# A change to a kernel

A Trainium2 kernel in raw Bass. Each change is traced through the code before it is run; then its result is given, and at the end why.

## The inputs

The reference program's inputs, by name, type and shape:

~~~text
x: float32 [2, 256, 96, 96]
L0_conv_w_a: float32 [9, 256, 3, 3]
L0_conv_w_b: float32 [9, 256, 3, 3]
L0_conv_w_c: float32 [9, 256, 3, 3]
L0_conv_w_d: float32 [9, 256, 3, 3]
L0_conv_w_proj: float32 [256, 1280, 1, 1]
L0_conv_b_proj: float32 [256]
L0_conv_gn_gamma: float32 [256]
L0_conv_gn_beta: float32 [256]
L0_ffn_router_w: float32 [8, 256]
L0_ffn_w1: float32 [8, 256, 256]
L0_ffn_b1: float32 [8, 256]
L0_ffn_w2: float32 [8, 256, 256]
L0_ffn_b2: float32 [8, 256]
~~~

## The kernel

This version passes the check below. Parts that the changes do not touch are left out, as marked.

~~~python
from contextlib import ExitStack
import numpy as np
import concourse.bass as bass
from concourse import mybir
ALU = mybir.AluOpType
ACT = mybir.ActivationFunctionType
AX = mybir.AxisListType
F32 = mybir.dt.float32
F32R = mybir.dt.float32r
F16 = mybir.dt.float16
I32 = mybir.dt.int32
ds = bass.ds
IMAGES, C, H, W = 2, 256, 96, 96
CC = C // 128
PIX = H * W
TOKENS = IMAGES * PIX
DILS = (1, 4, 8, 12)
NB = len(DILS)
PAD = max(DILS)
RT = 48
BANKS = 4
TAPS = 9
GCOL = 3 * NB * 3 * TAPS
FCOL = NB * TAPS
R = 4
T = R * W
GROUPS = H // R
# ... lines 28 to 31 left out
GN_GROUPS = 32
XPAD = 4
XROWS16, XCOLS16 = H + 2 * XPAD, W + 2
CLASSES = 16
UNITS1 = 16
STEPS = UNITS1 + 3 * CLASSES
HALF = 288
# ... lines 39 to 41 left out
E = 8
TC = 384
TT = TC // 128
# ... lines 45 to 48 left out
ITILES = PIX // 128
HELD = 3
BT = 2
BLOCKS = ITILES // BT
RX = 3
RY = 2
TOP = 2
S = 256
# ... lines 57 to 71 left out
def at(start, n, step=1):
    return slice(start, start + (n - 1) * step + 1, step)
# ... lines 74 to 123 left out
    same = (g[:, None] == g[None, :]).astype(np.float32) / (C // GN_GROUPS)
# ... lines 125 to 139 left out
def build(nc, a):
    with ExitStack() as ctx:
        def sbuf(on, name, shape, dt=F32):
            return on.enter_context(nc.sbuf_tensor(name, shape, dt))
        def psum(on, name, shape, dt=F32):
            return on.enter_context(nc.psum_tensor(name, shape, dt))
        def sem(name):
            return ctx.enter_context(nc.semaphore(name))
# ... lines 148 to 155 left out
        x_dram = a["x"].rearrange("m (cc p) h w -> m p cc (h w)", p=128)
        out_dram = a["out"].rearrange("m (cc p) h w -> m p cc (h w)", p=128)
# ... lines 158 to 168 stand in the diff
        before = sbuf(ctx, "before", [128, 2, 128], F16)
# ... lines 170 to 174 left out
        router_sum = sbuf(ctx, "router_sum", [128, E])
# ... lines 176 to 192 left out
        with ExitStack() as r1:
# ... lines 194 to 207 left out
            r_either = sbuf(r1, "r_either", [128, TP + 1, E], F16)
# ... lines 209 to 211 left out
        with ExitStack() as r1:
            taps = sbuf(r1, "taps", [W, RT, NB, 3, TAPS])
            f_low = sbuf(r1, "f_low", [W, 2, R2 * FCOL])
# ... lines 215 to 233 stand in the diff
        with ExitStack() as r1:
            tables0 = Tables(r1, "tables0")
        with ExitStack() as r1:
# ... lines 237 to 251 left out
        y_acc = sbuf(conv, "y_acc", [128, CC, PIX])
# ... lines 253 to 311 left out
        x_loaded = sems("x_loaded0 x_loaded1")
        rows_stored = sems("rows_stored0 rows_stored1")
        tok_ready, mv_done, std_done, rstd_done, nmr_done = sems(
            "tok_ready mv_done std_done rstd_done nmr_done")
        xn_done, rows_hi_done, rows_done, ch_ready, xc_hi_done, xc_done = sems(
            "xn_done rows_hi_done rows_done ch_ready xc_hi_done xc_done")
        product_ready, product_kept, taps_centre, taps_near, taps_added = sems(
            "product_ready product_kept taps_centre taps_near taps_added")
        c_consts_in, shift_loaded = sems("c_consts_in shift_loaded")
        f_taken, f_max, f_dve, f_sub, f_exp, f_hi_done, f_split, ft_copied = sems(
            "f_taken f_max f_dve f_sub f_exp f_hi_done f_split ft_copied")
        band_ready, band_hi_done, band_done = sems("band_ready band_hi_done band_done")
        out_ready, cat_hi_done, cat_done, proj_done, y_added = sems(
            "out_ready cat_hi_done cat_done proj_done y_added")
# ... lines 326 to 328 left out
        gn_dve, gn_act, gn_pe = sems("gn_dve gn_act gn_pe")
# ... lines 330 to 335 left out
        rs_ready, rs_done = sems("rs_ready rs_done")
# ... lines 337 to 367 left out
        UNSCALE = 1.0 / (SCALE * SCALE)
        def after(eng, signal, count):
            if count > 0:
                eng.wait_ge(signal, count)
# ... lines 372 to 419 left out
        def unit(s):
            if s <= UNITS1:
                return 4 * s
            n, b = divmod(s - UNITS1, 3)
            return 4 * UNITS1 + 14 * n + 4 * b
# ... lines 425 to 430 left out
        class Schedule:
            def __init__(self, ticks, relu_from, add_from):
                self.ticks = ticks[:SLOTS]
                turn = lambda first, late: {self.ticks[2 * b + first] + late: b for b in range(BLOCKS) if 2 * b + first >= 0}
                self.relu, self.add = turn(*relu_from), turn(*add_from)
# ... lines 436 to 439 left out
                return self.ticks[TP * p + TP - 1] + 6 + 2 * (h * TT + TT - 1)
# ... lines 441 to 446 stand in the diff
            return r * SLOTS_KEPT + sum(i < ITILES or ranked_in(i) is not None for i in range(k))
        SLOTS_KEPT = sum(i < ITILES or ranked_in(i) is not None for i in range(SLOTS))
# ... lines 449 to 455 stand in the diff
            return 16 * sum(1 if early(k) else 2 for k in range(g % OB, g + 1, OB))
# ... lines 457 to 463 left out
        Y_UNITS = UNITS1 + CLASSES
# ... lines 465 to 528 left out
        def _(sp):
# ... lines 530 to 539 left out
            for m in range(IMAGES):
                enter(sp, m * (2 * N_ENG) + N_ENG)
                def fill_rest(i):
                    r, e = divmod(i, E)
                    first = r * XBLOCK + E * CAP + e * S
                    sp.dma_start(xs_dram[first:first + S], a["k_fill"][r, E + e]).then_inc(filled, 16)
                def store_rows(k):
                    sp.wait_ge(rows_done, m * GROUPS + k + 1)
                    dst = rows_dram[m, XPAD + k * R:XPAD + (k + 1) * R, 1:1 + W].rearrange("r x c -> x r c")
                    sp.dma_start(dst, rows_st[:, k % 2].rearrange("p r z c -> p r (z c)")).then_inc(rows_stored[k % 2], 16)
# ... lines 550 to 556 stand in the diff
                    if m == 0 and 3 <= k < 3 + len(later):
# ... lines 558 to 569 left out
                for u in range(2):
                    sp.wait_ge(rows_stored[u], 16 * (m + 1) * (GROUPS // 2))
# ... lines 572 to 587 left out
                def store_residual(g):
                    sp.wait_ge(r_resd, TT * (g + 1))
                    half = g % 2 * TT
                    sp.dma_start(res_dram[g], r_res[:, half:half + TT].rearrange("p k c -> p (k c)")).then_inc(r_stored[g % 2], 16)
# ... lines 592 to 594 left out
                for s in range(STEPS):
# ... lines 596 to 600 left out
                    behind = s - UNITS1 - 18
# ... lines 602 to 607 stand in the diff
            while kept < 2 * CPAIRS:
                store_residual(kept)
                kept += 1
            for n in range((STEPS - UNITS1 - 18 + 1) // 2, 18):
# ... lines 612 to 658 left out
        @block.tensor
# ... lines 660 to 670 stand in the diff
                for c in range(CC):
                    pe.transpose(ps_k[:, c * 128:(c + 1) * 128], r_x[:, j % RX, c, k * 128:(k + 1) * 128], ident[:])
                for c in range(CC):
                    mm = pe.matmul(ps_k[:, 256 + t % TP * E:256 + (t % TP + 1) * E], r_x[:, j % RX, c, k * 128:(k + 1) * 128],
                                   router[:, c], start=c == 0, stop=c == CC - 1)
                mm.then_inc(r_tok, 1)
# ... lines 677 to 688 left out
            def routing(r, u):
                k = plans[r].slot.get(u)
                if k is not None:
                    after(pe, r_kept, slots_before(r, k))
# ... lines 693 to 696 left out
            for m in range(IMAGES):
                enter(pe, m * (2 * N_ENG) + N_ENG)
# ... lines 699 to 723 stand in the diff
                                              xn[:, k % 2, r, c * 128:(c + 1) * 128], ident[0:W, 0:W])
                    mm.then_inc(ch_ready, 1)
                def tap_products(k, r):
                    pe.wait_ge(xc_done, N + k + 1)
                    n = unit_at["tap", m, k, r]
                    wait_free(pe, n)
                    for c in range(CC):
                        mm = three_passes(pe, ps_a[0:W, n % BANKS, 0:GCOL],
                                          [z[:, k % 2, c, r * W:(r + 1) * W] for z in (xc_hi, xc_lo)],
                                          [wg[:, p, c] for p in range(2)], c == 0, c == CC - 1)
                    mm.then_inc(product_ready, 1)
                def own_products(k, o):
# ... lines 736 to 739 left out
                    for c in range(CC):
                        mm = three_passes(pe, ps_a[:, n % BANKS, 0:T],
# ... lines 742 to 744 left out
                def logits(b):
# ... lines 746 to 750 left out
                    for d in range(NB):
                        for i, j in enumerate((0, 2)):
                            mm = pe.matmul(out[:, :, d, :], shift[:, 2 * d + i], taps[:, row:row + R2, d, j, :],
                                           start=d == 0 and i == 0, stop=d == NB - 1 and i == 1, skip_group_check=True)
                    mm.then_inc(product_ready, 1)
                def turn_filters(b, h):
# ... lines 757 to 761 left out
                    for r in range(R2 // 2):
                        mm = pe.transpose(ps_ft[0:2 * FCOL, n % BANKS, r * W:(r + 1) * W],
                                          f16[:, h * (R2 // 2) + r].rearrange("p a f -> p (a f)"), ident16[:])
                    mm.then_inc(product_ready, 1)
                def late_products(k):
                    more = k + 1 < GROUPS
                    for o in range(CC):
# ... lines 769 to 772 left out
                        if more and turned_in(k + 1) is not None:
# ... lines 774 to 780 stand in the diff
                    if m == 0 and k == 0:
# ... lines 782 to 791 stand in the diff
                for o in range(CC):
                    own_products(GROUPS - 1, o)
# ... lines 794 to 838 left out
                def branch(s, c, j):
# ... lines 840 to 847 left out
                    for i in range(3 if b == 3 else 4):
# ... lines 849 to 864 left out
                        for k, (z, q) in enumerate(((0, 0), (0, 1), (1, 0))):
                            mm = pe.matmul(out, ring[:, (2 * p + z) * C + c * 128:(2 * p + z) * C + (c + 1) * 128],
                                           band_of[:, q, p * 72:(p + 1) * 72], start=k == 0, stop=k == 2)
                    mm.then_inc(out_ready, 1)
                def project(s, o, half):
# ... lines 870 to 874 left out
                    for c in range(CC):
                        mm = three_passes(pe, ps_y[:, o, half, 0:HALF],
# ... lines 877 to 879 left out
                    mm.then_inc(proj_done, 1)
                band(0, 0)
                band(0, 1)
                for s in range(STEPS):
                    if s + 1 < STEPS:
                        band(s + 1, 0)
                    for n in range(CC * parts(s)):
                        branch(s, n // parts(s), n % parts(s))
                        if m:
                            routing(0, unit(s) + n)
                        if s and n in (1, 3):
                            project(s - 1, n // 2, 0)
# ... lines 892 to 897 stand in the diff
                    leave(pe)
            def turn_in(n):
                u, x = n % 2, n % EX
                pe.wait_ge(e_loaded[x], 16 * (n // EX + 1))
                for j in range(S // 128):
                    for c in range(CC):
                        mm = pe.transpose(ps_x[:, u, c, j * 128:(j + 1) * 128], e_x[:, x, j, c * 128:(c + 1) * 128],
                                          ident[:])
                mm.then_inc(e_turned, 1)
            def first_product(n):
# ... lines 908 to 910 left out
                for f in range(CC):
                    for c in range(CC):
                        mm = three_passes(pe, ps_1[:, u, f], [w1_now[:, u, p, c, f * 128:(f + 1) * 128] for p in range(2)],
                                          [z[:, u, c] for z in (e_hi, e_lo)], c == 0, c == CC - 1)
                mm.then_inc(e_first, 1)
            def second_product(n):
# ... lines 917 to 921 left out
                for j in range(S // 128):
                    for f in range(CC):
                        mm = three_passes(pe, ps_2[:, u, j], [z[:, u, f, j * 128:(j + 1) * 128] for z in (h_hi, h_lo)],
# ... lines 925 to 927 left out
            def turn_out(g):
# ... lines 929 to 931 left out
                for k in range(TT):
                    for c in range(CC):
                        mm = pe.transpose(ps_t[:, u, c, k * 128:(k + 1) * 128],
                                          o_sum[:, g % 2, k, c * 128:(c + 1) * 128], ident[:])
                mm.then_inc(o_turned, 1)
            turn_in(0)
            turn_in(1)
            pe.wait_ge(y_added, 4 * IMAGES * Y_UNITS)
            for n in range(STREAM):
                first_product(n)
                routing(1, 4 * n)
                if n + 2 < STREAM:
# ... lines 944 to 950 stand in the diff
                    pe.wait_ge(r_kept, slots_before(2, 0))
# ... lines 952 to 963 left out
        def _(act):
# ... lines 965 to 968 left out
            def weights_hi(n):
# ... lines 970 to 972 left out
                elif n == 1:
                    act.wait_ge(wp_loaded, 16)
                    act.activation(flat(wp_own[:, 0]), wp_stage[:, 0:own], ACT.Copy).then_inc(w_hi_done, 1)
# ... lines 976 to 983 stand in the diff
                after(act, r_tok, BT * (j - RX + 1))
                after(act, r_x1, j - RY + 1)
                act.dma_start(r_x[:, j % RX], x_dram[r, :, :, here]).then_inc(r_loaded[j % RX], 16)
                act.dma_start(r_y[:, j % RY], y_dram[r, :, :, here]).then_inc(r_loaded[j % RX], 16)
            def relu_block(j):
                r = j // BLOCKS
                act.wait_ge(r_loaded[j % RX], 32 * (j // RX + 1))
                for c in range(CC):
                    last = act.activation(r_y[:, j % RY, c], r_y[:, j % RY, c], ACT.Relu,
                                          bias=gn_bias[:, r, c:c + 1], scale=gn_scale[:, r, c:c + 1])
                last.then_inc(r_relu, 1)
            def keep_slot(r, k):
                p = r * CPAIRS + k // TP
                if k < ITILES:
# ... lines 998 to 1002 left out
                    last = act.activation(r_ln[:, p % HELD, k % TP, 0:C], ps_k[:, 0:C], ACT.Copy)
                    if k % TP == TP - 1:
                        after(act, r_read, p - 1)
                        last = act.activation(r_raw[:, p % 2], ps_k[:, 256:256 + TP * E], ACT.Copy)
# ... lines 1007 to 1017 left out
            def residual(p, i):
# ... lines 1019 to 1022 left out
                act.activation(r_res[:, i], r_ln[:, p % HELD, i, 0:C], ACT.Identity,
                               bias=r_nmr[:, p % 2, i:i + 1], scale=r_more[:, p % 2, i:i + 1]).then_inc(r_resd, 1)
            def norm_tile(p, i):
                act.activation(r_ln[:, p % HELD, i, 0:C], r_ln[:, p % HELD, i, 0:C], ACT.Identity,
                               bias=r_nmr[:, p % 2, i:i + 1], scale=r_rstd[:, p % 2, i:i + 1]).then_inc(r_lnd, 1)
# ... lines 1028 to 1047 left out
                        norm_tile(r * CPAIRS + p, i)
# ... lines 1049 to 1067 stand in the diff
                    act.wait_ge(product_ready, n + 1)
                    act.activation(g_rows[:, k % 2, r].rearrange("p i b k -> p (i b k)"),
                                   ps_a[0:W, n % BANKS, 0:GCOL], ACT.Copy).then_inc(product_kept, 1)
                def keep_own(k, o):
# ... lines 1072 to 1078 left out
                    act.activation(y_acc[:, o, k * T:(k + 1) * T], ps_a[:, n % BANKS, 0:T], ACT.Identity,
                                   bias=gn_par[:, 0, o:o + 1]).then_inc(product_kept, 1)
# ... lines 1081 to 1089 left out
                def step(k):
                    turned = turned_in(k)
                    act.wait_ge(ch_ready, N + k + 1)
                    act.activation(xc_hi[:, k % 2], ps_ch[:, :, 0:T], ACT.Copy).then_inc(xc_hi_done, 1)
# ... lines 1094 to 1107 stand in the diff
                            keep_filters(turned, 1)
                    keep_products(k, 0)
                    keep_products(k, 1)
# ... lines 1111 to 1125 stand in the diff
                        act.dma_start(filt_t[2 * FCOL:KF], a["k_codes"]).then_inc(c_consts_in, 16)
                keep_products(GROUPS - 1, 2)
                keep_products(GROUPS - 1, 3)
                for o in range(CC):
                    keep_own(GROUPS - 1, o)
# ... lines 1131 to 1144 left out
                def cat(s, c, j):
                    n = unit(s) + c * parts(s) + j
                    act.wait_ge(out_ready, m * UNITS + n + 1)
                    act.activation(cat_pixels(cat_hi[:, s % 2, c], s, j), out_pixels(ps_o[:, n % 2], s), ACT.Copy,
                                   scale=UNSCALE).then_inc(cat_hi_done, 1)
# ... lines 1150 to 1153 left out
                def weights_split(i, z):
                    if z == 0:
                        act.wait_ge(ws_loaded[i % 2], 16 * (i // 2 + 1))
                        after(act, ws_stored[i % 2], 16 * (i // 2))
                    act.activation(ws_out[:, i % 2, z, 0], ws_in[:, i % 2, z], ACT.Copy).then_inc(ws_hi, 1)
                def store_weights(i):
                    act.wait_ge(ws_lo, 2 * (i + 1))
# ... lines 1161 to 1177 stand in the diff
                    if s + 1 < STEPS:
                        band_hi(s + 1, 0)
                    for n in range(CC * parts(s)):
                        cat(s, n // parts(s), n % parts(s))
                        if n == 1 and s + 1 < STEPS:
# ... lines 1183 to 1188 left out
                            load_block(RY)
# ... lines 1190 to 1195 stand in the diff
            act.dma_start(w1[:, 0:EARLY_W].rearrange("p e z c -> p (e z c)").bitcast(F32),
                          w_dram[0, :, 0:EARLY_W].rearrange("p e z c -> p (e z c)")).then_inc(w_loaded_1, 16)
            act.wait_ge(proj_done, 4 * IMAGES * STEPS)
# ... lines 1199 to 1204 left out
            def hidden(n):
# ... lines 1206 to 1208 left out
                for f in range(CC):
                    last = act.activation(e_act[:, u, f], ps_1[:, u, f], ACT.Gelu, bias=b1_of[:, r, f, i:i + 1])
# ... lines 1211 to 1260 left out
            for n in range(STREAM):
                if n in (0, ETILES):
                    act.wait_ge(b1_steps, 5 * (n // ETILES + 1))
                hidden(n)
# ... lines 1265 to 1271 stand in the diff
                    load_block(BLOCKS + RY)
# ... lines 1273 to 1298 left out
        def _(dve):
            dve.memset(eps[:, 0:1], LN1_EPS)
            dve.memset(eps[:, 1:2], LN2_EPS)
            dve.memset(eps[:, 2:3], GN_EPS)
# ... lines 1303 to 1305 left out
            def weights_lo(n):
                stage = (wg_stage[:], wp_stage[:, 0:own], wp_stage[:, own:5 * own])[n]
# ... lines 1308 to 1334 stand in the diff
            def moments(r, k):
                t = r * ITILES + k
                p, i = divmod(t, TP)
                dve.wait_ge(r_kept, slots_before(r, k + 1))
                after(dve, r_moment, t)
                dve.bn_stats(r_stats[:], r_ln[:, p % HELD, i, 0:C]).then_inc(r_stat, 1)
                dve.wait_ge(r_stat, t + 1)
                dve.bn_aggr(r_mv[:, p % 2, i], r_stats[:]).then_inc(r_moment, 1)
            def deviations(p):
                dve.wait_ge(r_dev, p + 1)
                after(dve, r_lnd, TP * (p - 1))
                dve.reciprocal(r_rstd[:, p % 2], r_std[:]).then_inc(r_rst, 1)
# ... lines 1347 to 1485 left out
            def routing(r, u):
# ... lines 1487 to 1507 left out
                for part in range(3):
                    p = plan.pair_rank.get(u - 2 - part)
                    if p is not None:
                        place(r, p, part)
                for part in range(5):
                    if plan.pair_rank.get(u - 4 - 2 * part) == CPAIRS - 1:
                        tables(r, part)
            for m in range(IMAGES):
                enter(dve, m * (2 * N_ENG) + N_ENG)
# ... lines 1517 to 1541 stand in the diff
                    n, u, done = unit_at["logits", m, b], b % 2, m * BATCHES + b
                    row = (b * R2 + PAD) % RT
                    dve.wait_ge(product_ready, n + 1)
                    dve.tensor_tensor(rows(f_low[:, u]), rows(ps_a[0:W, n % BANKS, 0:R2 * FCOL]), taps[:, row:row + R2, :, 1, :],
                                      ALU.add).then_inc(f_taken, 1)
# ... lines 1547 to 1549 left out
                    dve.tensor_tensor(nine(f_low[:, u]), nine(f_low[:, u]), fred[:, 2 * u].unsqueeze(2).broadcast_to([W, R2 * NB, TAPS]),
                                      ALU.subtract).then_inc(f_sub, 1)
                def weights(b):
# ... lines 1553 to 1555 left out
                    dve.tensor_reduce(fred[:, 1], nine(f_low[:, b % 2]), AX.X, ALU.add).then_inc(f_dve, 1)
                    dve.wait_ge(f_dve, base + 1)
                    dve.reciprocal(fred[:, 3], fred[:, 1]).then_inc(f_dve, 1)
                    dve.wait_ge(f_dve, base + 2)
                    dve.scalar_tensor_tensor(out=nine(f_low[:, b % 2]), in0=nine(f_low[:, b % 2]), scalar=SCALE,
                                             in1=fred[:, 3].unsqueeze(2).broadcast_to([W, R2 * NB, TAPS]),
                                             op0=ALU.mult, op1=ALU.mult).then_inc(f_dve, 1)
# ... lines 1563 to 1568 left out
                    dve.tensor_tensor(f16[:, :, 1], filters, f16[:, :, 0], ALU.subtract).then_inc(f_split, 1)
# ... lines 1570 to 1581 stand in the diff
                    if summed_in(k) is not None:
                        lower(summed_in(k))
                    if weighed_in(k) is not None:
                        weights(weighed_in(k))
# ... lines 1586 to 1598 stand in the diff
                lower(BATCHES - 2)
# ... lines 1600 to 1604 left out
                def band_lo(s, j):
                    k, first, n = KIN[kind(s)], j * halves(s)[0], halves(s)[j]
                    dve.wait_ge(band_hi_done, 2 * (m * STEPS + s) + j + 1)
                    dve.scalar_tensor_tensor(out=bands[0:k, s % 2, 1, first:first + n], in0=ps_b[0:k, 0:n], scalar=0.0,
                                             in1=bands[0:k, s % 2, 0, first:first + n],
                                             op0=ALU.max, op1=ALU.subtract).then_inc(band_done, 1)
                def split(s, c, j):
                    n = unit(s) + c * parts(s) + j
                    dve.wait_ge(cat_hi_done, m * UNITS + n + 1)
                    dve.scalar_tensor_tensor(out=cat_pixels(cat_lo[:, s % 2, c], s, j), in0=out_pixels(ps_o[:, n % 2], s),
                                             scalar=UNSCALE, in1=cat_pixels(cat_hi[:, s % 2, c].bitcast(F32), s, j),
                                             op0=ALU.mult, op1=ALU.subtract).then_inc(cat_done, 1)
                def add(s, o, half):
                    if s == UNITS1 + 2 and o == 0 and half == 0:
                        dve.wait_ge(y_added, 4 * (m * Y_UNITS + UNITS1))
                    dve.wait_ge(proj_done, 4 * (m * STEPS + s) + 2 * o + half + 1)
                    here = grid_pixels(y_acc[:, o], s, half)
                    dve.tensor_tensor(here, chunk_pixels(ps_y[:, o, half, 0:HALF], s), here, ALU.add).then_inc(y_added, 1)
                def seen(ry, n):
                    o, i = n // 6, n % 6
                    if n == 0:
                        dve.wait_ge(y_added, 4 * (m * Y_UNITS + UNITS1 + 4 * ry + 4))
# ... lines 1627 to 1632 stand in the diff
                                      ALU.subtract).then_inc(ws_lo, 1)
                def adds(s, o):
                    if s >= 0 and last_branch(s):
                        for half in range(2):
                            add(s, o, half)
# ... lines 1638 to 1642 left out
                for s in range(STEPS):
                    if s + 1 < STEPS:
                        band_lo(s + 1, 0)
                    for n in range(CC * parts(s)):
# ... lines 1647 to 1649 left out
                        for i in range(SPLITS):
                            if not m and s == split_step(i) and n in (0, 2):
# ... lines 1652 to 1654 left out
                        if m:
# ... lines 1656 to 1669 stand in the diff
            dve.drain()
            def input_lo(n):
                u, x = n % 2, n % EX
                r, i = divmod(n, ETILES)
                dve.wait_ge(e_hi_done, n + 1)
                dve.tensor_tensor(e_lo[:, u], ps_x[:, u], e_hi[:, u].bitcast(F32), ALU.subtract).then_inc(e_lo_done, 1)
                if r:
                    dve.wait_ge(e_scattered[n % EO], 16 * (S // 128) * ((n - ETILES) // EO + 1))
                dve.scalar_tensor_tensor(out=e_dest[:, i], in0=e_x[:, x, :, MARK], scalar=erank[r][:, i:i + 1],
                                         in1=e_x[:, x, :, MARK + 1], op0=ALU.is_gt, op1=ALU.add).then_inc(e_used, 1)
            def hidden_lo(n):
                u = n % 2
                dve.wait_ge(h_hi_done, n + 1)
                dve.tensor_tensor(h_lo[:, u], e_act[:, u], h_hi[:, u].bitcast(F32), ALU.subtract).then_inc(h_lo_done, 1)
# ... lines 1684 to 1710 left out
            def weigh_first(g):
# ... lines 1712 to 1717 left out
                for k in range(TT):
                    t = g * TT + k
                    rest = res_early[:, g - GROUPS_OUT, k] if early(g) else o_acc[:, n, k]
                    dve.scalar_tensor_tensor(out=o_acc[:, n, k], in0=o_y[:, n, k, 0], scalar=gate[:, 0, t:t + 1],
                                             in1=rest, op0=ALU.mult, op1=ALU.add).then_inc(o_first, 1)
            def weigh_second(g):
                n = g % OB
                after(dve, o_turned, g - 1)
                for k in range(TT):
                    t = g * TT + k
                    dve.wait_ge(o_first, t + 1)
                    last = dve.scalar_tensor_tensor(out=o_sum[:, g % 2, k], in0=o_y[:, n, k, 1], scalar=gate[:, 1, t:t + 1],
                                                    in1=o_acc[:, n, k], op0=ALU.mult, op1=ALU.add)
                last.then_inc(o_summed, 1)
            input_lo(0)
# ... lines 1733 to 1739 stand in the diff
                    add_block(BLOCKS)
# ... lines 1741 to 1890 left out
~~~

## The check

Each version is built for the chip and then run in the instruction-level simulator with its race detector on. The run must end, and the outputs must be finite and agree with the reference within bounds. A version can fail by a data race, a semaphore race, a deadlock, NaN or inf, wrong values, a read of memory that it has not written, or a refusal by the build. The simulator fills memory that was never written with NaN and refuses most reads of bytes that still belong to an earlier tile.

## Change 1, to the kernel above

~~~diff
--- before.py
+++ after.py
@@ -158,11 +158,11 @@
         ident = sbuf(ctx, "ident", [128, 128])
         eps = sbuf(ctx, "eps", [128, 3])
         gn_par = sbuf(ctx, "gn_par", [128, 3, CC])
-        gn_stat = sbuf(ctx, "gn_stat", [128, CC, 24 * 6])
+        gn_stat = sbuf(ctx, "gn_stat", [128, CC, 26 * 6])
         gn_scale = sbuf(ctx, "gn_scale", [128, IMAGES, CC])
         gn_bias = sbuf(ctx, "gn_bias", [128, IMAGES, CC])
         gn_mv = sbuf(ctx, "gn_mv", [128, CC, 2])
-        gn_tmp = sbuf(ctx, "gn_tmp", [128, 6, CC])
+        gn_tmp = sbuf(ctx, "gn_tmp", [128, 7, CC])
         same = sbuf(ctx, "same", [128, 128])
         router = sbuf(ctx, "router", [128, CC, E])
         order = sbuf(ctx, "order", [128, E])
@@ -215,19 +215,18 @@
             f16 = sbuf(r1, "f16", [W, R2, 2, FCOL], F16)
             fred = sbuf(r1, "fred", [W, 4, R2 * NB])
             shift = sbuf(r1, "shift", [W, 2 * NB, W])
+            xn = sbuf(r1, "xn", [W, 2, R, C])
             x_in = sbuf(r1, "x_in", [128, 2, CC, T])
-            xn = sbuf(r1, "xn", [W, 2, R, C])
-            with ExitStack() as r2:
-                ones = sbuf(r2, "ones", [128, 128])
-            rows_st = sbuf(r1, "rows_st", [W, 2, R, 2, C], F16)
-            xc_hi = sbuf(r1, "xc_hi", [128, 2, CC, T], F32R)
-            xc_lo = sbuf(r1, "xc_lo", [128, 2, CC, T], F32R)
-            g_rows = sbuf(r1, "g_rows", [W, 2, R, 3, NB, 3 * TAPS])
             stats = sbuf(r1, "stats", [128, 2, 4, 6])
             mv = sbuf(r1, "mv", [128, 2, 4, 2])
             std = sbuf(r1, "std", [128, 2, 4])
             rstd = sbuf(r1, "rstd", [128, 2, 4])
             nmr = sbuf(r1, "nmr", [128, 2, 4])
+            rows_st = sbuf(r1, "rows_st", [W, 2, R, 2, C], F16)
+            xc_hi = sbuf(r1, "xc_hi", [128, 2, CC, T], F32R)
+            xc_lo = sbuf(r1, "xc_lo", [128, 2, CC, T], F32R)
+            g_rows = sbuf(r1, "g_rows", [W, 2, R, 3, NB, 3 * TAPS])
+            ones = sbuf(r1, "ones", [128, 128])
         with ExitStack() as r1:
             ws_in = sbuf(r1, "ws_in", [128, 2, 2, CC * C])
             ws_out = sbuf(r1, "ws_out", [128, 2, 2, 2, CC * C], F32R)
@@ -441,6 +440,9 @@
             def placed(self, p):
                 return max(self.ticks[TP * p + RANK_AT] + 4, self.ticks[TP * p + TP - 1] + 17)
         plans = (Schedule(conv_ticks, (-2, 2), (-1, 1)), Schedule(expert_ticks, (-3, 1), (-3, 3)))
+        def gn_sums(m):
+            return [ps_g[:, i, 0:CC] for i in range(2)] if m else [ps_ch[:, i, T:T + CC] for i in range(2)]
+        rs_sums = ps_ch[:, 0, T + 64:T + 64 + E]
         def ranked_in(k):
             return (k - RANK_AT) // TP if k >= RANK_AT and (k - RANK_AT) % TP == 0 else None
         def slots_before(r, k):
@@ -449,7 +451,7 @@
         ALL_PAIRS, ALL_BLOCKS = IMAGES * CPAIRS, IMAGES * BLOCKS
         TABLE_ENDS, TABLE_ALL = 1, 21
         def split_step(i):
-            return 5 + 7 * i
+            return 2 + 2 * i
         def early(g):
             return GROUPS_OUT <= g < GROUPS_OUT + EARLY
         def out_loads(g):
@@ -550,7 +552,7 @@
                 for k in range(GROUPS):
                     if k >= 2:
                         sp.wait_ge(tok_ready, m * GROUPS + k - 1)
-                    if m or k >= 2:
+                    if k >= 2:
                         sp.dma_start(x_in[:, k % 2], x_dram[m, :, :, k * T:(k + 1) * T]).then_inc(x_loaded[k % 2], 16)
                     if k == 2:
                         sp.dma_start(shift[:], a["k_shift"]).then_inc(shift_loaded, 16)
@@ -602,6 +604,9 @@
                     if behind >= 0 and behind % 2 == 0:
                         store_rows_of(behind // 12, behind % 12 // 2)
                 if not m:
+                    sp.wait_ge(out_ready, unit(STEPS - 2))
+                    for k in range(2):
+                        sp.dma_start(x_in[:, k], x_dram[1, :, :, k * T:(k + 1) * T]).then_inc(x_loaded[k], 16)
                     for n in range((STEPS - UNITS1 - 18 + 1) // 2, 24):
                         store_rows_of(n // 6, n % 6)
                     leave(sp)
@@ -660,11 +665,25 @@
         def _(pe):
             leave(pe)
             pe.wait_ge(ident_in, 16)
-            def group_sums(m, banks):
-                pe.wait_ge(gn_dve, 9 * m + 1)
-                pe.matmul(banks[:, 0, 0:CC], same[:], gn_mv[:, :, 0], start=True, stop=True).then_inc(gn_pe, 1)
-                pe.wait_ge(gn_dve, 9 * m + 4)
-                pe.matmul(banks[:, 1, 0:CC], same[:], gn_tmp[:, 2], start=True, stop=True).then_inc(gn_pe, 1)
+            def group_sums(m, part):
+                pe.wait_ge(gn_dve, 10 * m + (1, 5)[part])
+                pe.matmul(gn_sums(m)[part], same[:], (gn_mv[:, :, 0], gn_tmp[:, 2])[part],
+                          start=True, stop=True).then_inc(gn_pe, 1)
+            def tokens(n):
+                m, k = divmod(n, GROUPS)
+                u = k % 2
+                pe.wait_ge(x_loaded[u], 16 * (m * (GROUPS // 2) + k // 2 + 1))
+                after(pe, xn_done, n)
+                for r in range(R):
+                    for c in range(CC):
+                        mm = pe.transpose(ps_tok[0:W, r, c * 128:(c + 1) * 128],
+                                          x_in[:, u, c, r * W:(r + 1) * W], ident[:])
+                mm.then_inc(tok_ready, 1)
+            def router_columns():
+                pe.wait_ge(rs_ready, 1)
+                for c in range(CC):
+                    mm = pe.matmul(rs_sums, ones[:], router[:, c], start=c == 0, stop=c == CC - 1)
+                mm.then_inc(rs_ready, 1)
             def turn_tile(t):
                 j, k = divmod(t, BT)
                 pe.wait_ge(r_x1, j + 1)
@@ -699,25 +718,13 @@
                 N = m * GROUPS
                 if m:
                     pe.wait_ge(consts_in, 16 * N_CONST)
-                    group_sums(0, ps_a)
-                    pe.wait_ge(gn_dve, 8)
-                    pe.wait_ge(rs_ready, 1)
-                    for c in range(CC):
-                        mm = pe.matmul(ps_a[:, 1, 0:E], ones[:], router[:, c], start=c == 0, stop=c == CC - 1)
-                    mm.then_inc(rs_ready, 1)
-                    pe.wait_ge(rs_done, 1)
-                def tokens(k):
-                    u = k % 2
-                    pe.wait_ge(x_loaded[u], 16 * (m * (GROUPS // 2) + k // 2 + 1))
-                    after(pe, xn_done, N + k)
-                    for r in range(R):
-                        for c in range(CC):
-                            mm = pe.transpose(ps_tok[0:W, r, c * 128:(c + 1) * 128],
-                                              x_in[:, u, c, r * W:(r + 1) * W], ident[:])
-                    mm.then_inc(tok_ready, 1)
                 def channels(k):
                     pe.wait_ge(xn_done, N + k + 1)
                     after(pe, xc_done, N + k)
+                    if m and k in (2, 4):
+                        group_sums(0, k // 2 - 1)
+                    if m and k == 6:
+                        router_columns()
                     for r in range(R):
                         for c in range(CC):
                             mm = pe.transpose(ps_ch[:, c, r * W:(r + 1) * W],
@@ -774,7 +781,7 @@
                             turn_filters(turned_in(k + 1), o)
                 def step(k):
                     if k + 1 < GROUPS:
-                        tokens(k + 1)
+                        tokens(N + k + 1)
                     channels(k)
                     if k:
                         late_products(k - 1)
@@ -782,10 +789,11 @@
                         pe.wait_ge(w_lo_done, 1)
                     tap_products(k, 0)
                     tap_products(k, 1)
-                tokens(0)
+                if not m:
+                    tokens(0)
                 for k in range(GROUPS):
                     if k == 7:
-                        pe.wait_ge(shift_loaded, m * 16 + 16)
+                        pe.wait_ge(shift_loaded, 16)
                     step(k)
                 tap_products(GROUPS - 1, 2)
                 tap_products(GROUPS - 1, 3)
@@ -892,6 +900,9 @@
                             project(s - 1, n // 2, 1)
                         if n == 1 and s + 1 < STEPS:
                             band(s + 1, 1)
+                if not m:
+                    pe.wait_ge(band_done, 2 * STEPS)
+                    tokens(GROUPS)
                 for n in range(4):
                     project(STEPS - 1, n // 2, n % 2)
                 if not m:
@@ -944,7 +955,8 @@
                     turn_in(n + 2)
                 if n == 0:
                     pe.wait_ge(r_kept, slots_before(1, 0))
-                    group_sums(1, ps_g)
+                    for part in range(2):
+                        group_sums(1, part)
                 routing(1, 4 * n + 1)
                 g = out_group_at(n - 3)
                 if g == 0:
@@ -976,8 +988,19 @@
                 else:
                     act.activation(flat(wp[:, 0]), wp_stage[:, own:5 * own], ACT.Copy).then_inc(w_hi_done, 1)
             def group_deviation(m):
-                act.wait_ge(gn_dve, 9 * m + 5)
+                act.wait_ge(gn_dve, 10 * m + 6)
                 act.activation(gn_tmp[:, 4], gn_tmp[:, 3], ACT.Sqrt, bias=eps[:, 2:3]).then_inc(gn_act, 1)
+            def deviation(n):
+                act.wait_ge(mv_done, n + 1)
+                act.activation(std[0:W, n % 2], mv[0:W, n % 2, :, 1], ACT.Sqrt, bias=eps[0:W, 0:1]).then_inc(std_done, 1)
+            def normalise(n):
+                act.wait_ge(nmr_done, n + 1)
+                if n % GROUPS >= 2:
+                    act.wait_ge(rows_done, n - 1)
+                for r in range(R):
+                    last = act.activation(xn[:, n % 2, r], ps_tok[0:W, r], ACT.Identity,
+                                          bias=nmr[0:W, n % 2, r:r + 1], scale=rstd[0:W, n % 2, r:r + 1])
+                last.then_inc(xn_done, 1)
             def load_block(j):
                 r, i = divmod(j, BLOCKS)
                 here = slice(i * BT * 128, (i + 1) * BT * 128)
@@ -1049,19 +1072,6 @@
             for m in range(IMAGES):
                 enter(act, m * (2 * N_ENG) + N_ENG)
                 N = m * GROUPS
-                if m:
-                    group_deviation(0)
-                def deviation(k):
-                    act.wait_ge(mv_done, N + k + 1)
-                    act.activation(std[0:W, k % 2], mv[0:W, k % 2, :, 1], ACT.Sqrt, bias=eps[0:W, 0:1]).then_inc(std_done, 1)
-                def normalise(k):
-                    act.wait_ge(nmr_done, N + k + 1)
-                    if k >= 2:
-                        act.wait_ge(rows_done, N + k - 1)
-                    for r in range(R):
-                        last = act.activation(xn[:, k % 2, r], ps_tok[0:W, r], ACT.Identity,
-                                              bias=nmr[0:W, k % 2, r:r + 1], scale=rstd[0:W, k % 2, r:r + 1])
-                    last.then_inc(xn_done, 1)
                 def keep_products(k, r):
                     after(act, taps_added, N + k - 1)
                     n = unit_at["tap", m, k, r]
@@ -1094,14 +1104,14 @@
                     if k:
                         keep_products(k - 1, 2)
                     if k + 1 < GROUPS:
-                        deviation(k + 1)
+                        deviation(N + k + 1)
                     if k:
                         keep_own(k - 1, 0)
                         if turned is not None:
                             keep_filters(turned, 0)
                         keep_products(k - 1, 3)
                     if k + 1 < GROUPS:
-                        normalise(k + 1)
+                        normalise(N + k + 1)
                     if k:
                         keep_own(k - 1, 1)
                         if turned is not None:
@@ -1111,15 +1121,17 @@
                     if summed_in(k) is not None and summed_in(k) % 2 == 1:
                         exponentials(summed_in(k) - 1)
                         exponentials(summed_in(k))
-                deviation(0)
-                normalise(0)
                 if m == 0:
+                    deviation(0)
+                    normalise(0)
                     weights_hi(0)
                     weights_hi(1)
                 for k in range(GROUPS):
                     step(k)
                     if m == 0 and k == 0:
                         weights_hi(2)
+                    if m and k == 5:
+                        group_deviation(0)
                     if m == 0 and k == 4:
                         act.dma_start(sel[:], a["k_sel"]).then_inc(c_consts_in, 16)
                     if m == 0 and k == 10:
@@ -1161,17 +1173,17 @@
                     act.dma_start(w_dram[i // 4, :, i % 4 * 2:i % 4 * 2 + 2], ws_out[:, i % 2].bitcast(F32)).then_inc(ws_stored[i % 2], 16)
                 def split_weights(s, n):
                     for i in range(SPLITS):
-                        if s == split_step(i) - 4 and n == 2:
+                        if s == split_step(i) - 2 and n == 2:
                             load_weights(i)
                         if s == split_step(i) and n in (0, 2):
                             weights_split(i, n // 2)
-                        if s == split_step(i) + 2 and n == 0:
+                        if s == split_step(i) + 1 and n == 0:
                             store_weights(i)
                 if m:
                     act.wait_ge(y_stored, 16 * 24)
                     for j in range(RY):
                         load_block(j)
-                    act.wait_ge(gn_dve, 9)
+                    act.wait_ge(gn_dve, 10)
                 band_hi(0, 0)
                 band_hi(0, 1)
                 for s in range(STEPS):
@@ -1190,6 +1202,8 @@
                         if m:
                             routing(0, unit(s) + n)
                 if not m:
+                    deviation(GROUPS)
+                    normalise(GROUPS)
                     for u in range(2):
                         act.wait_ge(ws_stored[u], 16 * SPLITS // 2)
                     leave(act)
@@ -1265,7 +1279,7 @@
                 if n == 0:
                     group_deviation(1)
                 if n == 1:
-                    act.wait_ge(gn_dve, 18)
+                    act.wait_ge(gn_dve, 20)
                     relu_block(BLOCKS)
                 if n == 2:
                     relu_block(BLOCKS + 1)
@@ -1308,27 +1322,47 @@
                 w = (wg, wp_own, wp)[n]
                 dve.wait_ge(w_hi_done, n + 1)
                 dve.tensor_tensor(flat(w[:, 1]), stage, flat(w[:, 0]).bitcast(F32), ALU.subtract).then_inc(w_lo_done, 1)
-            def group_factors(m, banks):
-                b = 9 * m
-                for c in range(CC):
-                    last = dve.bn_aggr(gn_mv[:, c], gn_stat[:, c])
-                last.then_inc(gn_dve, 1)
-                dve.wait_ge(gn_pe, 2 * m + 1)
-                dve.tensor_tensor(gn_tmp[:, 0], gn_mv[:, :, 0], banks[:, 0, 0:CC], ALU.subtract).then_inc(gn_dve, 1)
-                dve.wait_ge(gn_dve, b + 2)
-                dve.tensor_tensor(gn_tmp[:, 1], gn_tmp[:, 0], gn_tmp[:, 0], ALU.mult).then_inc(gn_dve, 1)
-                dve.wait_ge(gn_dve, b + 3)
-                dve.tensor_tensor(gn_tmp[:, 2], gn_tmp[:, 1], gn_mv[:, :, 1], ALU.add).then_inc(gn_dve, 1)
-                dve.wait_ge(gn_pe, 2 * m + 2)
-                dve.tensor_copy(gn_tmp[:, 3], banks[:, 1, 0:CC]).then_inc(gn_dve, 1)
-                dve.wait_ge(gn_act, m + 1)
-                dve.reciprocal(gn_tmp[:, 5], gn_tmp[:, 4]).then_inc(gn_dve, 1)
-                dve.wait_ge(gn_dve, b + 6)
-                dve.tensor_tensor(gn_scale[:, m], gn_tmp[:, 5], gn_par[:, 1], ALU.mult).then_inc(gn_dve, 1)
-                dve.wait_ge(gn_dve, b + 7)
-                dve.tensor_tensor(gn_tmp[:, 0], banks[:, 0, 0:CC], gn_scale[:, m], ALU.mult).then_inc(gn_dve, 1)
-                dve.wait_ge(gn_dve, b + 8)
-                dve.tensor_tensor(gn_bias[:, m], gn_par[:, 2], gn_tmp[:, 0], ALU.subtract).then_inc(gn_dve, 1)
+            def group_factors(m, part):
+                b, sums = 10 * m, gn_sums(m)
+                if part == 0:
+                    for c in range(CC):
+                        last = dve.bn_aggr(gn_mv[:, c], gn_stat[:, c])
+                    last.then_inc(gn_dve, 1)
+                elif part == 1:
+                    dve.wait_ge(gn_pe, 2 * m + 1)
+                    dve.tensor_copy(gn_tmp[:, 6], sums[0]).then_inc(gn_dve, 1)
+                    dve.wait_ge(gn_dve, b + 2)
+                    dve.tensor_tensor(gn_tmp[:, 0], gn_mv[:, :, 0], gn_tmp[:, 6], ALU.subtract).then_inc(gn_dve, 1)
+                    dve.wait_ge(gn_dve, b + 3)
+                    dve.tensor_tensor(gn_tmp[:, 1], gn_tmp[:, 0], gn_tmp[:, 0], ALU.mult).then_inc(gn_dve, 1)
+                    dve.wait_ge(gn_dve, b + 4)
+                    dve.tensor_tensor(gn_tmp[:, 2], gn_tmp[:, 1], gn_mv[:, :, 1], ALU.add).then_inc(gn_dve, 1)
+                elif part == 2:
+                    dve.wait_ge(gn_pe, 2 * m + 2)
+                    dve.tensor_copy(gn_tmp[:, 3], sums[1]).then_inc(gn_dve, 1)
+                else:
+                    dve.wait_ge(gn_act, m + 1)
+                    dve.reciprocal(gn_tmp[:, 5], gn_tmp[:, 4]).then_inc(gn_dve, 1)
+                    dve.wait_ge(gn_dve, b + 7)
+                    dve.tensor_tensor(gn_scale[:, m], gn_tmp[:, 5], gn_par[:, 1], ALU.mult).then_inc(gn_dve, 1)
+                    dve.wait_ge(gn_dve, b + 8)
+                    dve.tensor_tensor(gn_tmp[:, 0], gn_tmp[:, 6], gn_scale[:, m], ALU.mult).then_inc(gn_dve, 1)
+                    dve.wait_ge(gn_dve, b + 9)
+                    dve.tensor_tensor(gn_bias[:, m], gn_par[:, 2], gn_tmp[:, 0], ALU.subtract).then_inc(gn_dve, 1)
+            def statistics(n):
+                dve.wait_ge(tok_ready, n + 1)
+                for r in range(R):
+                    dve.bn_stats(stats[0:W, n % 2, r], ps_tok[0:W, r])
+                dve.drain()
+                for r in range(R):
+                    last = dve.bn_aggr(mv[0:W, n % 2, r], stats[0:W, n % 2, r])
+                last.then_inc(mv_done, 1)
+            def factors(n):
+                dve.wait_ge(std_done, n + 1)
+                dve.reciprocal(rstd[0:W, n % 2], std[0:W, n % 2]).then_inc(rstd_done, 1)
+                dve.wait_ge(rstd_done, n + 1)
+                dve.scalar_tensor_tensor(out=nmr[0:W, n % 2], in0=mv[0:W, n % 2, :, 0], scalar=-1.0, in1=rstd[0:W, n % 2],
+                                         op0=ALU.mult, op1=ALU.mult).then_inc(nmr_done, 1)
             def add_block(j):
                 dve.wait_ge(r_relu, j + 1)
                 dve.tensor_tensor(r_x[:, j % RX], r_x[:, j % RX], r_y[:, j % RY], ALU.add).then_inc(r_x1, 1)
@@ -1517,25 +1551,8 @@
                 N = m * GROUPS
                 if m:
                     dve.memset(ones[:], 1.0).then_inc(rs_ready, 1)
-                    group_factors(0, ps_a)
-                    dve.wait_ge(rs_ready, 2)
-                    dve.tensor_copy(router_sum[:], ps_a[:, 1, 0:E]).then_inc(rs_done, 1)
                     dve.wait_ge(consts_in, 16 * N_CONST)
                     dve.tensor_copy(next_slot[:], region[:, 0])
-                def statistics(k):
-                    dve.wait_ge(tok_ready, N + k + 1)
-                    for r in range(R):
-                        dve.bn_stats(stats[0:W, k % 2, r], ps_tok[0:W, r])
-                    dve.drain()
-                    for r in range(R):
-                        last = dve.bn_aggr(mv[0:W, k % 2, r], stats[0:W, k % 2, r])
-                    last.then_inc(mv_done, 1)
-                def factors(k):
-                    dve.wait_ge(std_done, N + k + 1)
-                    dve.reciprocal(rstd[0:W, k % 2], std[0:W, k % 2]).then_inc(rstd_done, 1)
-                    dve.wait_ge(rstd_done, N + k + 1)
-                    dve.scalar_tensor_tensor(out=nmr[0:W, k % 2], in0=mv[0:W, k % 2, :, 0], scalar=-1.0, in1=rstd[0:W, k % 2],
-                                             op0=ALU.mult, op1=ALU.mult).then_inc(nmr_done, 1)
                 nine = lambda z: z.rearrange("p (g k) -> p g k", k=TAPS)
                 rows = lambda z: z.rearrange("p (r b k) -> p r b k", r=R2, b=NB)
                 def lower(b):
@@ -1570,12 +1587,17 @@
                 def step(k):
                     u = k % 2
                     if k + 1 < GROUPS:
-                        statistics(k + 1)
+                        statistics(N + k + 1)
                     dve.wait_ge(xc_hi_done, N + k + 1)
+                    if m and k in (2, 4):
+                        group_factors(0, k // 2)
+                    if m and k == 6:
+                        dve.wait_ge(rs_ready, 2)
+                        dve.tensor_copy(router_sum[:], rs_sums).then_inc(rs_done, 1)
                     dve.tensor_tensor(xc_lo[:, u], ps_ch[:, :, 0:T], xc_hi[:, u].bitcast(F32),
                                       ALU.subtract).then_inc(xc_done, 1)
                     if k + 1 < GROUPS:
-                        factors(k + 1)
+                        factors(N + k + 1)
                     dve.wait_ge(xn_done, N + k + 1)
                     after(dve, rows_stored[u], 16 * (m * (GROUPS // 2) + k // 2))
                     dve.tensor_scalar(rows_st[:, u, :, 0], xn[:, u], SCALE, None, ALU.mult).then_inc(rows_hi_done, 1)
@@ -1586,13 +1608,17 @@
                     dve.wait_ge(rows_hi_done, N + k + 1)
                     dve.scalar_tensor_tensor(out=rows_st[:, u, :, 1], in0=xn[:, u], scalar=SCALE, in1=rows_st[:, u, :, 0],
                                              op0=ALU.mult, op1=ALU.subtract).then_inc(rows_done, 1)
-                statistics(0)
-                factors(0)
                 if m == 0:
+                    statistics(0)
+                    factors(0)
                     weights_lo(0)
                     weights_lo(1)
                 for k in range(GROUPS):
                     step(k)
+                    if m and k == 0:
+                        group_factors(0, 0)
+                    if m and k == 5:
+                        group_factors(0, 3)
                     if m == 0 and k == 0:
                         weights_lo(2)
                 weights(BATCHES - 3)
@@ -1627,6 +1653,12 @@
                     rows = y_acc[:, o].rearrange("p (y x) -> p y x", x=W)[:, at(ry + 16 * i, 4, 4)]
                     k = (6 * ry + i) * 6
                     dve.bn_stats(gn_stat[:, o, k:k + 6], rows)
+                def seen_class(rx, o):
+                    dve.wait_ge(y_added, 4 * (m * Y_UNITS + UNITS1 + 12 + rx) + 2 * o + 2)
+                    for half in range(2):
+                        here = y_acc[:, o].rearrange("p (y x) -> p y x", x=W)[:, at(3 + 48 * half, 12, 4), at(rx, 24, 4)]
+                        k = (18 + 2 * rx + half) * 6
+                        dve.bn_stats(gn_stat[:, o, k:k + 6], here)
                 def weights_rest(i, z):
                     dve.wait_ge(ws_hi, 2 * i + z + 1)
                     dve.tensor_tensor(ws_out[:, i % 2, z, 1], ws_in[:, i % 2, z], ws_out[:, i % 2, z, 0].bitcast(F32),
@@ -1656,14 +1688,21 @@
                             routing(0, unit(s) + n)
                         if n in (1, 3):
                             adds(s - 1, n // 2)
+                    rx, o = divmod(s - UNITS1 - 40, 3)
+                    if rx >= 0 and o < CC:
+                        seen_class(rx, o)
                     ry, late = divmod(s - UNITS1 - 13, 12)
                     if s >= UNITS1 + 13 and late < 6:
                         for n in range(2):
                             seen(ry, 2 * late + n)
+                if not m:
+                    statistics(GROUPS)
                 for o in range(CC):
                     adds(STEPS - 1, o)
-                for n in range(12):
-                    seen(3, n)
+                    if not m and o == 0:
+                        factors(GROUPS)
+                for o in range(CC):
+                    seen_class(3, o)
                 if not m:
                     leave(dve)
             dve.memset(r_ln[:, 0, :, MARK:XC], 0.0)
@@ -1733,7 +1772,8 @@
             input_lo(1)
             first_biases(0)
             dve.memset(r_ln[:, 1, :, MARK:XC], 0.0)
-            group_factors(1, ps_g)
+            for part in range(4):
+                group_factors(1, part)
             for n in range(STREAM):
                 hidden_lo(n)
                 if n == 2:
~~~

### Trace

1. The hunks in order.
- Allocation: `gn_stat` grows to 26*6 columns and `gn_tmp` to 7 rows. `xn`, `x_in`, `stats` to `nmr` move ahead of `rows_st`. `ones` gets its own bytes.
- `gn_sums(0)` is `ps_ch[:, i, 384:386]` and `rs_sums` is `ps_ch[:, 0, 448:456]`. `split_step` becomes `2 + 2 * i`.
- SP: the two first `x_in` loads of image 1 move to the end of image 0, behind `out_ready`.
- PE: `group_sums` is split in two, `tokens` counts globally, `router_columns` is new, `shift_loaded` is awaited at 16, and `tokens(GROUPS)` runs before `leave`.
- ACT: `deviation(24)` and `normalise(24)` run before `leave`. `gn_dve` counts 10 per image. Weight loads move to step−2 and stores to step+1.
- DVE: `group_factors` has four parts, `statistics(24)` and `factors(24)` run early, and `seen_class` replaces `seen(3, n)`.

2. `gn_dve` for image 0. Part 0 gives 1, part 1 gives 2 to 5, part 2 gives 6, part 3 gives 7 to 10. PE waits for 1 and 5, ACT for 6 and 10. Image 1 waits for 11, 15, 16 and 20. Every count names the intended instruction.

3. A deadlock among the parts? Part 0 follows DVE `step(0)`, and PE needs it in `channels(2)`. Part 1 sits in DVE `step(2)` behind `xc_hi_done >= 27`, which follows `ch_ready` 27 and therefore the group matmul; PE needs it in `channels(4)`. ACT's `group_deviation(0)` after `step(5)` needs count 6, given in DVE `step(4)`. DVE part 3 after `step(5)` waits on `gn_act`, so ACT `step(5)` must end without DVE `step(6)`. It needs `mv_done` 31, `nmr_done` 31 and `xc_done` 30 (through PE), all from DVE `step(5)`, and `taps_added` 28. The producer of `taps_added` is left out. The printed waits form no cycle.

4. PSUM banks of `ps_ch`. The new matmul follows `after(pe, xc_done, N + k)`. That count comes from the `xc_lo` subtract of group k−1, which itself follows ACT's copy through `xc_hi_done`, so the banks are free when PE writes. DVE reads `sums[0]`, `sums[1]` and `rs_sums` after `dve.wait_ge(xc_hi_done, N + k + 1)` and before its own `xc_done` increment. The Trainium skill, "PSUM — Partial Sum Buffer", states that VectorE's queue is strict FIFO, so the next transposes wait behind these reads. The later transposes clear only written-bits, not columns 384 onward. `router_columns` accumulates two matmuls back to back with nothing between them. The slices need 456 of 512 columns, and the declaration of `ps_ch` is left out.

5. Removed waits. `pe.wait_ge(gn_dve, 8)` and `pe.wait_ge(rs_done, 1)` guarded `ps_a`, which these sums no longer use. Part 3 now reads the mean from `gn_tmp[:, 6]`, written in part 1. `rs_ready` reaches 1 from the memset and 2 from the matmul that waits for 1, so each count has one source. `ones` is written at image 1 entry before PE reads it.

6. `x_loaded`. Image 0 gives each slot 12 loads, 192 in total, and the early loads bring it to 208. `tokens(24)` waits `16 * (12 + 0 + 1)` = 208 on slot 0 and `tokens(25)` waits 208 on slot 1. The load for k=2 of image 1 waits `tok_ready >= 25`, given by `tokens(24)`. These agree. `shift_loaded` is still incremented at `k == 2` for both images by the printed line, while PE waits only for 16. If nothing guards that line, image 1's logits read `shift` unordered with the second DMA. The lines after it are left out, but the condition `if k == 2:` is printed without `m == 0`.

7. Following step 6. In the old code PE waited `m * 16 + 16` = 32 at k=7 of image 1, which confirms a second load. The diff shows the unchanged context `if k == 2: sp.dma_start(shift[:], a["k_shift"]).then_inc(shift_loaded, 16)` inside `for m in range(IMAGES)`. In the new code the wait for 16 is already met by image 0's load, so PE passes it at once. The second DMA writes `shift[:]` during image 1. PE's `logits` reads `shift[:, 2 * d + i]` after k=7.

8. Does another wait close it? SP issues the `shift` DMA right after the `x_in` load for k=2, and before the loads for k=3 onward. PE waits on `x_loaded` for those later loads. The Trainium skill, "DMA: Bandwidth & Descriptors", states that completion is not in issue order per issuing engine and that only a DMA's own full semaphore count says its data landed. `shift` spans 96 partitions and `x_in` 128, both on 16 engines, but their partition shares are separate transfers with separate semaphores. That page does note that a semaphore write lands after earlier writes of the same DMA engine, which might make the bytes arrive in practice. It still directs the reader to wait on the DMA's own semaphore, and no printed line waits `shift_loaded >= 32`. The write and the matmul reads are left unordered by any wait on the writer, even though the bytes are the same values. `shift` is declared in an `r1` scope that other scopes overlay, so the reload also matters for its content.

9. The early chain for group 24. SP waits `out_ready >= unit(62)` = 64 + 14·15 + 4 = 278. PE waits `band_done >= 128` before writing `ps_tok`, which suggests that `ps_tok` shares banks with `ps_b`; the declarations are left out. `normalise(24)` writes `xn[:, 0]` without a `rows_done` wait, since 24 % 24 = 0. The last reader of that slot was group 22, a phase earlier. `x_in`, `xn` and `stats` overlay a convolution-phase scope. The faster `split_step` ends the uses of `ws_in` and `ws_out` earlier: loads at steps 0, 2, 4, splits at 2, 4, 6, stores at 3, 5, 7. The load for i+2 falls on step 4 + 2i, after split i at 2 + 2i. Its waits and the overlay offsets are left out, so this place stays open.

10. `seen_class`. For s = 56, 57 rx is 0, for 59, 60 rx is 1, for 62, 63 rx is 2, and rx 3 follows the loop. Class 12 + rx is added at s = 16 + 3(12 + rx) + 3 = 55 + 3rx, before the wait at 56 + 3rx, so DVE does not wait on itself. For rx=3, o=1, m=0 the count is 4·31 + 4 = 128 = 4·`Y_UNITS`. Entries 18 to 25 fill columns 108 to 155 of 156. Each covers 12 × 24 = 288 pixels, against 384 for entries 0 to 17; the total is 18·384 + 8·288 = 9216 = `PIX`. How `bn_aggr` weighs unequal counts the Trainium skill does not say. `seen(3, n)` would need s ≥ 65 and does not run in the loop.

11. Weighing. The missing wait on the second `shift` load stands on printed lines and holds on every schedule: a DMA write at k=2 of image 1 and matmul reads from k=7, with no wait on `shift_loaded` at 32. Possible earlier faults lie in the overlays of step 9, at the end of image 0, and would also be races or reads of another tile's bytes. Wrong statistics from step 10 would show only at the end. The forecast is a data race on `shift` between the SP load and PE's `logits` in image 1.

Verdict before the run: it fails with a data race (chance of passing: 14 in 100).

### Result

The version passed the check.

## Why change 1 passed

A near version failed with a data race:

~~~text
PsumBankConflict: PSUM bank conflict (core 0): PE WRITE(ps_ch) and the earlier DVE READ(ps_ch) both use PSUM bank 2, partitions 0-31, and nothing orders them: the earlier instruction is DVE instruction #1061 and engine PE is only synchronized with DVE instructions through #1058.
Prior Instruction I-43660 : DVE TensorTensor wait:S[gn_pe]>=1 out=[dt.float32@gn_tmp_set:[[12, 128], [1, 2]]] in=[dt.float32@gn_mv_set:[[4, 128], [2, 2]], dt.float32@ps_ch_set+384:[[1024, 128], [1, 2]]] op=AluOpType.subtract  update:S[gn_dve]++1
[cut]
~~~

From that version to this one (the hunks that bear on the fault; 6 others are left out):

~~~diff
--- before.py
+++ after.py
@@ -722,4 +722,8 @@
                     pe.wait_ge(xn_done, N + k + 1)
                     after(pe, xc_done, N + k)
+                    if m and k in (2, 4):
+                        group_sums(0, k // 2 - 1)
+                    if m and k == 6:
+                        router_columns()
                     for r in range(R):
                         for c in range(CC):
@@ -792,8 +796,4 @@
                         pe.wait_ge(shift_loaded, 16)
                     step(k)
-                    if m and k in (2, 4):
-                        group_sums(0, k // 2 - 1)
-                    if m and k == 6:
-                        router_columns()
                 tap_products(GROUPS - 1, 2)
                 tap_products(GROUPS - 1, 3)
@@ -1331,8 +1331,10 @@
                 elif part == 1:
                     dve.wait_ge(gn_pe, 2 * m + 1)
-                    dve.tensor_tensor(gn_tmp[:, 0], gn_mv[:, :, 0], sums[0], ALU.subtract).then_inc(gn_dve, 1)
+                    dve.tensor_copy(gn_tmp[:, 6], sums[0]).then_inc(gn_dve, 1)
                     dve.wait_ge(gn_dve, b + 2)
+                    dve.tensor_tensor(gn_tmp[:, 0], gn_mv[:, :, 0], gn_tmp[:, 6], ALU.subtract).then_inc(gn_dve, 1)
+                    dve.wait_ge(gn_dve, b + 3)
                     dve.tensor_tensor(gn_tmp[:, 1], gn_tmp[:, 0], gn_tmp[:, 0], ALU.mult).then_inc(gn_dve, 1)
-                    dve.wait_ge(gn_dve, b + 3)
+                    dve.wait_ge(gn_dve, b + 4)
                     dve.tensor_tensor(gn_tmp[:, 2], gn_tmp[:, 1], gn_mv[:, :, 1], ALU.add).then_inc(gn_dve, 1)
                 elif part == 2:
@@ -1342,9 +1344,9 @@
                     dve.wait_ge(gn_act, m + 1)
                     dve.reciprocal(gn_tmp[:, 5], gn_tmp[:, 4]).then_inc(gn_dve, 1)
-                    dve.wait_ge(gn_dve, b + 6)
+                    dve.wait_ge(gn_dve, b + 7)
                     dve.tensor_tensor(gn_scale[:, m], gn_tmp[:, 5], gn_par[:, 1], ALU.mult).then_inc(gn_dve, 1)
-                    dve.wait_ge(gn_dve, b + 7)
-                    dve.tensor_tensor(gn_tmp[:, 0], sums[0], gn_scale[:, m], ALU.mult).then_inc(gn_dve, 1)
                     dve.wait_ge(gn_dve, b + 8)
+                    dve.tensor_tensor(gn_tmp[:, 0], gn_tmp[:, 6], gn_scale[:, m], ALU.mult).then_inc(gn_dve, 1)
+                    dve.wait_ge(gn_dve, b + 9)
                     dve.tensor_tensor(gn_bias[:, m], gn_par[:, 2], gn_tmp[:, 0], ALU.subtract).then_inc(gn_dve, 1)
             def statistics(n):
@@ -1588,4 +1590,9 @@
                         statistics(N + k + 1)
                     dve.wait_ge(xc_hi_done, N + k + 1)
+                    if m and k in (2, 4):
+                        group_factors(0, k // 2)
+                    if m and k == 6:
+                        dve.wait_ge(rs_ready, 2)
+                        dve.tensor_copy(router_sum[:], rs_sums).then_inc(rs_done, 1)
                     dve.tensor_tensor(xc_lo[:, u], ps_ch[:, :, 0:T], xc_hi[:, u].bitcast(F32),
                                       ALU.subtract).then_inc(xc_done, 1)
@@ -1609,9 +1616,8 @@
                 for k in range(GROUPS):
                     step(k)
-                    if m and k in (0, 3, 5, 6):
-                        group_factors(0, (0, 3, 5, 6).index(k))
-                    if m and k == 7:
-                        dve.wait_ge(rs_ready, 2)
-                        dve.tensor_copy(router_sum[:], rs_sums).then_inc(rs_done, 1)
+                    if m and k == 0:
+                        group_factors(0, 0)
+                    if m and k == 5:
+                        group_factors(0, 3)
                     if m == 0 and k == 0:
                         weights_lo(2)
~~~

The riskiest place is `ps_ch`, where the group sums at columns 384 onward share banks with the `channels` transposes. The Trainium skill, "PSUM — Partial Sum Buffer", states that two engines must be ordered per bank and quadrant even on disjoint columns. The message applies the same rule.

In the near version `group_factors` part 1 ran after DVE `step(3)`, so its read of `sums[0]` (I-43660, `ps_ch_set+384`) came after the subtract that raises `xc_done` to 28. PE's `channels(4)` waits for that count and for `xn_done` 29, both raised without that read. Its transposes are likely the unnamed PE write into bank 2. The gap from #1058 to #1061 fits the `nmr_done` instruction, the two `rows_st` writes and then the read.

The passing version puts the reads between `dve.wait_ge(xc_hi_done, N + k + 1)` and the `xc_done` increment. It puts the matmuls behind `after(pe, xc_done, N + k)`. Part 3 reads `gn_tmp[:, 6]` instead of PSUM.

The `shift` reload that the trace blamed is in the passing version. It is likely covered by PE's wait on the later `x_in` load. The simulator's pass does not settle this for the chip.

The trace in hindsight. Step 8 went wrong. It noted that a semaphore write "lands after earlier writes of the same DMA engine", then dismissed this because "no printed line waits `shift_loaded >= 32`". It assumed that only the writer's own semaphore can order the reload.

The Trainium skill, "DMA: Bandwidth & Descriptors", says each engine takes descriptors in ring order and that a semaphore increment lands only after every earlier write from that engine. Its counterexample is a later DMA on fewer engines. SP issues the 128-partition `x_in` load for k=3 after the `shift` load, on all 16 engines. `tokens(27)` waits `x_loaded[1]` at 16·(12+1+1) = 224, in `step(2)`, well before k=7. That likely covers every `shift` write. No run isolates this, and left-out lines may add a wait.

Step 6 already rested on the same assumption where it said that image 1's logits read `shift` "unordered with the second DMA". Step 11's "holds on every schedule" was therefore unsupported. Step 8's "the reload also matters for its content" rested on offsets that are not printed. Step 1 misread one hunk: `xn` and `x_in` already stood ahead of `rows_st`; only `stats` to `nmr` moved there, while `xn` moved ahead of `x_in`. Step 4 closed the real risk correctly, and the counts in steps 2, 6, 9 and 10 recount.

To carry over. When small results move into spare columns of a PSUM bank that a loop keeps rewriting, check that every read of them precedes the increment that releases the next PE write to that bank. Before calling a lowered DMA wait a certain race, check whether the reader waits for the full count of a later 16-engine DMA from the same queue.
